# A change to a kernel

A Trainium2 kernel in Tile for eight cores. Each change is traced through the code before it is run; then its result is given, and at the end why.

## The inputs

From the reference program:

~~~python
kernel_name = 'mk_sandwich_d1_jaxref_r8_1482c4'
_drawn_inputs = setup_float32
def setup_float32(seed: int=0):
    np.random.seed(seed)
    _w = jnp.asarray
    def _L0_attn_setup():
        import jax, jax.numpy as jnp
        import numpy as np
        B, N, E = (2, 256, 256)
        H, D = (16, 128)
        BASE = 10000.0
        def rope(t, offset=0):
            d = t.shape[-1]
            pos = jnp.arange(t.shape[1], dtype=jnp.float32) + offset
            inv = BASE ** (-jnp.arange(0, d, 2, dtype=jnp.float32) / d)
            ang = pos[:, None] * inv[None, :]
            cos = jnp.cos(ang)[None, :, None, :]
            sin = jnp.sin(ang)[None, :, None, :]
            t1, t2 = (t[..., :d // 2], t[..., d // 2:])
            return jnp.concatenate([t1 * cos - t2 * sin, t2 * cos + t1 * sin], axis=-1)
        key = jax.random.key(0)
        ks = jax.random.split(key, 6)
        s = lambda k, shape, fan: jax.random.normal(k, shape, jnp.float32) / np.sqrt(fan)
        return {'x': jax.random.normal(ks[0], (B, N, E), jnp.float32), 'Wq': s(ks[1], (H * D, E), E), 'Wkv': s(ks[2], (2 * D, E), E), 'Wkvh': s(ks[3], (2 * H, E), E), 'Wg': s(ks[4], (2 * H, E), E), 'Wout': s(ks[5], (E, H * D), H * D)}
    _L0_attn_in = _L0_attn_setup()
    def _L0_ffn_setup():
        import jax, jax.numpy as jnp
        import numpy as np
        GROUP_SIZE = 64
        def ternary_quant(w_fp32, g=GROUP_SIZE):
            w = w_fp32.astype(jnp.bfloat16)
            w_g = w.reshape(-1, g)
            scale = jnp.clip(jnp.mean(jnp.abs(w_g), axis=-1, keepdims=True), 1e-08, None)
            q = jnp.clip(jnp.round(w_g / scale), -1, 1)
            w_hat = (q * scale).reshape(w.shape)
            return w + jax.lax.stop_gradient(w_hat - w)
        def rms_norm(x):
            eps = jnp.finfo(x.dtype).eps.astype(jnp.float32)
            xf = x.astype(jnp.float32)
            inv = jax.lax.rsqrt(jnp.mean(xf * xf, axis=-1, keepdims=True) + eps)
            return (xf * inv).astype(x.dtype)
        key = jax.random.key(0)
        k1, k2, k3 = jax.random.split(key, 3)
        B, S, D = (2, 256, 256)
        H = 4 * D
        x = jax.random.normal(k1, (B, S, D), dtype=jnp.float32).astype(jnp.bfloat16)
        w_gate_up = jax.random.normal(k2, (2 * H, D), dtype=jnp.float32) * 0.02
        w_proj = jax.random.normal(k3, (D, H), dtype=jnp.float32) * 0.02
        return {'x': x, 'w_gate_up': w_gate_up, 'w_proj': w_proj}
    _L0_ffn_in = _L0_ffn_setup()
    _d = {'L0_attn_x': _L0_attn_in['x'], 'L0_attn_Wq': _L0_attn_in['Wq'], 'L0_attn_Wkv': _L0_attn_in['Wkv'], 'L0_attn_Wkvh': _L0_attn_in['Wkvh'], 'L0_attn_Wg': _L0_attn_in['Wg'], 'L0_attn_Wout': _L0_attn_in['Wout'], 'L0_ffn_w_gate_up': _L0_ffn_in['w_gate_up'], 'L0_ffn_w_proj': _L0_ffn_in['w_proj']}
    _x0 = _d['L0_attn_x']
    _d['L0_attn_x'] = jax.random.normal(jax.random.fold_in(jax.random.key(0), 1), (16, 256, 256), dtype=_x0.dtype)
    del _x0
    return _d
def setup_float32(seed=0):
    import zlib
    import numpy as np
    out = dict(_drawn_inputs(seed))
    spreads = {}
    factors = {}
    for name, (base, spread) in spreads.items():
        noise = np.random.default_rng([zlib.crc32(name.encode()), seed]).standard_normal(out[name].shape)
        drawn = base * np.exp(spread * noise) if base else spread * noise
        out[name] = jnp.asarray(drawn.astype(out[name].dtype))
    for name, factor in factors.items():
        out[name] = (out[name] * factor).astype(out[name].dtype)
    return out
def setup_inputs():
    return {k: jnp.asarray(v).astype(jnp.bfloat16) for k, v in setup_float32(0).items()}
~~~

## The kernel

This version passes the check below.

~~~python
import numpy as np
from concourse import mybir
from concourse.masks import make_identity
BF = mybir.dt.bfloat16
F32 = mybir.dt.float32
AF = mybir.ActivationFunctionType
ALU = mybir.AluOpType
RANKS = ("core_a", "core_b", "hbm")
ALL = [list(range(8))]
B, N, E, H, D = 2, 256, 256, 16, 128
HID = 1024
T = B * N
NT = T // 128
SCALE = 1.0 / float(np.sqrt(D))
def input_shard_spec():
    return {
        "L0_attn_x": (RANKS, None, None),
        "L0_attn_Wout": (RANKS, None),
        "L0_ffn_w_gate_up": (RANKS, None),
        "L0_ffn_w_proj": (RANKS, None),
    }
def rope_tables():
    inv = (10000.0 ** (-np.arange(0, D, 2, dtype=np.float32) / np.float32(D))).astype(np.float32)
    ang = np.arange(N, dtype=np.float32)[None, :] * inv[:, None]
    cos = np.concatenate([np.cos(ang)] * 2, axis=0)
    sin = np.concatenate([np.sin(ang)] * 2, axis=0)
    return np.stack([cos, cos, sin, sin], axis=1).astype(np.float32)
def kernel(tc, ins, outs):
    nc = tc.nc
    import ml_dtypes
    x_d = ins["L0_attn_x"]
    wq_d, wkv_d, wkvh_d, wg_d = (ins["L0_attn_" + k] for k in ("Wq", "Wkv", "Wkvh", "Wg"))
    wout_d, gu_d, wp_d = ins["L0_attn_Wout"], ins["L0_ffn_w_gate_up"], ins["L0_ffn_w_proj"]
    out_d = outs[0]
    tables = nc.inline_tensor(rope_tables().astype(ml_dtypes.bfloat16), name="rope_tables")
    from contextlib import ExitStack
    with ExitStack() as es:
        const = es.enter_context(tc.tile_pool(name="const", bufs=1))
        duo = es.enter_context(tc.tile_pool(name="duo", bufs=2))
        work = es.enter_context(tc.tile_pool(name="work", bufs=3))
        small = es.enter_context(tc.tile_pool(name="small", bufs=4))
        psA = es.enter_context(tc.psum_pool(name="psA", bufs=2))
        psS = es.enter_context(tc.psum_pool(name="psS", bufs=2))
        psO = es.enter_context(tc.psum_pool(name="psO", bufs=3))
        psT = es.enter_context(tc.psum_pool(name="psT", bufs=1))
        pp = es.enter_context(tc.tile_pool(name="pp", bufs=6))
        x_sb = const.tile([128, NT, E], BF, name="x_sb")
        for b in range(B):
            (nc.sync, nc.scalar)[b].dma_start(
                out=x_sb[:, 2 * b : 2 * b + 2, :], in_=x_d[b, :, :].rearrange("(t p) e -> p t e", p=128)
            )
        wq_all = const.tile([128, 8, 2 * E], BF, name="wq_all")
        wq_sb = []
        for i in range(4):
            w = wq_all[:, 2 * i : 2 * i + 2, :].rearrange("p a (c e) -> p (a c) e", e=E)
            nc.sync.dma_start(
                out=w, in_=wq_d[i * 512 : (i + 1) * 512, :].rearrange("(s p) e -> p s e", p=128)
            )
            wq_sb.append(w)
        wkv_sb = const.tile([128, 2, E], BF, name="wkv_sb")
        nc.scalar.dma_start(out=wkv_sb[:], in_=wkv_d[:, :].rearrange("(s p) e -> p s e", p=128))
        wgh_sb = const.tile([64, E], BF, name="wgh_sb")
        nc.scalar.dma_start(out=wgh_sb[0:32, :], in_=wg_d[:, :])
        nc.scalar.dma_start(out=wgh_sb[32:64, :], in_=wkvh_d[:, :])
        ident = const.tile([128, 128], BF, name="ident")
        make_identity(nc, ident[:])
        identf = const.tile([32, 32], F32, name="identf")
        make_identity(nc, identf[:])
        nhalf = const.tile([128, NT], F32, name="nhalf")
        nc.vector.memset(nhalf[:], -0.5)
        ones_b = const.tile([128, 1], BF, name="ones_b")
        nc.vector.memset(ones_b[:], 1.0)
        zeros = const.tile([32, N], F32, name="zeros")
        nc.vector.memset(zeros[:], 0.0)
        tab = const.tile([128, 4, N], BF, name="tab")
        nc.gpsimd.dma_start(out=tab[:], in_=tables[:, :, :])
        cos2 = tab[:, 0:2, :].rearrange("p b n -> p (b n)")
        sin2 = tab[:, 2:4, :].rearrange("p b n -> p (b n)")
        wcat = const.tile([128, 12, 64], BF, name="wcat")
        wcf = wcat[:].rearrange("p g f -> p (g f)")
        nc.gpsimd.dma_start(
            out=wcf[:, 0:512].rearrange("p (s e) -> p s e", s=2), in_=gu_d[:, :].rearrange("(s p) e -> p s e", p=128)
        )
        nc.gpsimd.dma_start(out=wcf[:, 512:768], in_=wp_d[:, :].rearrange("e (j f) -> (e j) f", j=4))
        wo_sb = const.tile([128, 512], BF, name="wo_sb")
        nc.gpsimd.dma_start(out=wo_sb[:], in_=wout_d[:, :].rearrange("e (j f) -> (e j) f", j=4))
        def rsqrt(v, out):
            nc.gpsimd.tensor_tensor(out, v, nhalf[:, 0 : v.shape[1]], op=ALU.pow)
        def stats_of(src, nm, eps):
            st = small.tile([128, 6], F32, name=nm + "_st")
            nc.vector.bn_stats(st[:], src)
            mv = small.tile([128, 2], F32, name=nm + "_mv")
            nc.vector.bn_aggr(mv[:], st[:])
            r = small.tile([128, 1], F32, name=nm + "_r")
            if eps is not None:
                nc.vector.tensor_scalar(r[:], mv[:, 1:2], eps, None, op0=ALU.add)
                rsqrt(r[:], r[:])
            return mv, r
        xn = const.tile([128, NT, E], BF, name="xn")
        xnT = const.tile([128, 2, T], BF, name="xnT")
        for b in range(B):
            mv = small.tile([128, 2, 2], F32, name="mv0")
            for j in range(2):
                st = small.tile([128, 6], F32, name="st0")
                nc.vector.bn_stats(st[:], x_sb[:, 2 * b + j, :])
                nc.vector.bn_aggr(mv[:, j, :], st[:])
            r0 = small.tile([128, 2], F32, name="r0")
            nc.vector.tensor_scalar(r0[:], mv[:, :, 1], 1e-5, None, op0=ALU.add)
            rsqrt(r0[:], r0[:])
            pt = psT.tile([128, 2, N], BF, name="pt")
            for j in range(2):
                t = 2 * b + j
                nc.vector.tensor_scalar(
                    xn[:, t, :], x_sb[:, t, :], mv[:, j, 0:1], r0[:, j : j + 1], op0=ALU.subtract, op1=ALU.mult
                )
                for k in range(2):
                    nc.tensor.transpose(
                        pt[:, k, j * 128 : (j + 1) * 128], xn[:, t, k * 128 : (k + 1) * 128], ident[:]
                    )
            nc.vector.tensor_copy(xnT[:, :, b * N : (b + 1) * N], pt[:])
        wkvT = const.tile([128, 2, 256], BF, name="wkvT")
        wkS = const.tile([128, 2, 128], BF, name="wkS")
        wghT = const.tile([128, 2, 64], BF, name="wghT")
        p1 = psA.tile([128, 2, 512], BF, name="pa")
        for k in range(2):
            nc.tensor.transpose(p1[:, k, 256:320], wgh_sb[:, k * 128 : (k + 1) * 128], ident[0:64, 0:64])
        for s in range(2):
            for k in range(2):
                nc.tensor.transpose(
                    p1[:, k, s * 128 : (s + 1) * 128], wkv_sb[:, s, k * 128 : (k + 1) * 128], ident[:]
                )
        nc.scalar.copy(wghT[:], p1[:, :, 256:320])
        nc.scalar.copy(wkvT[:], p1[:, :, 0:256])
        nc.scalar.mul(wkS[:, :, 0:64], p1[:, :, 64:128], -1.0)
        nc.scalar.copy(wkS[:, :, 64:128], p1[:, :, 0:64])
        wqT = [const.tile([128, 2, 512], BF, name=f"wqT{i}") for i in range(4)]
        def wq_chunk(i):
            pq = psS.tile([128, 2, 512], BF, name="ps")
            for k in range(2):
                for s in range(4):
                    nc.tensor.transpose(
                        pq[:, k, s * 128 : (s + 1) * 128], wq_sb[i][:, s, k * 128 : (k + 1) * 128], ident[:]
                    )
            nc.scalar.copy(wqT[i][:], pq[:])
        pg = psO.tile([32, T], F32, name="po")
        for k in range(2):
            nc.tensor.matmul(pg[:], wghT[:, k, 0:32], xnT[:, k, :], start=k == 0, stop=k == 1)
        ph = psO.tile([32, T], F32, name="po")
        for k in range(2):
            nc.tensor.matmul(ph[:], wghT[:, k, 32:64], xnT[:, k, :], start=k == 0, stop=k == 1)
        sg = const.tile([32, T], F32, name="sg")
        nc.scalar.activation(sg[:], pg[:], AF.Tanh, scale=0.5)
        nc.vector.tensor_scalar(sg[:], sg[:], 0.5, 0.5, op0=ALU.mult, op1=ALU.add)
        dec = const.tile([32, T], F32, name="dec")
        kw = const.tile([32, T], F32, name="kw")
        khT = const.tile([32, T], F32, name="khT")
        kh = const.tile([128, NT, 16], F32, name="kh")
        vh = const.tile([128, NT, 16], F32, name="vh")
        for b in range(B):
            nc.vector.memset(dec[:, b * N : b * N + 1], 1.0)
        def heads_scalars(b):
            o = b * N
            nc.vector.tensor_tensor_scan(
                dec[:, o + 1 : o + N], sg[:, o : o + N - 1], zeros[:, 0 : N - 1], 1.0, op0=ALU.mult, op1=ALU.add
            )
            nc.vector.tensor_tensor(kw[:, o : o + N], ph[:, o : o + N], dec[:, o : o + N], op=ALU.mult)
            nc.vector.tensor_tensor_scan(
                khT[:, o : o + N], kw[:, o : o + N], zeros[:], 0.0, op0=ALU.add, op1=ALU.add
            )
            pk = psO.tile([128, 2, 32], F32, name="po")
            for j in range(2):
                nc.tensor.transpose(pk[:, j, :], khT[:, o + j * 128 : o + (j + 1) * 128], identf[:])
            nc.vector.tensor_scalar(kh[:, 2 * b : 2 * b + 2, :], pk[:, :, 0:16], SCALE, None, op0=ALU.mult)
            nc.vector.tensor_copy(vh[:, 2 * b : 2 * b + 2, :], pk[:, :, 16:32])
        heads_scalars(0)
        kpb = const.tile([128, T], BF, name="kpb")
        ksb = const.tile([128, T], BF, name="ksb")
        for w, dst in ((wkvT, kpb), (wkS, ksb)):
            p_ = psA.tile([128, T], F32, name="pa")
            for k in range(2):
                nc.tensor.matmul(p_[:], w[:, k, 0:128], xnT[:, k, :], start=k == 0, stop=k == 1)
            nc.scalar.copy(dst[:], p_[:])
        kr = const.tile([128, 2, T], BF, name="kr")
        for i, (u, w, op) in enumerate(((cos2, sin2, ALU.add), (sin2, cos2, ALU.subtract))):
            ta = work.tile([128, T], BF, name="ta")
            tb = work.tile([128, T], BF, name="tb")
            nc.vector.tensor_tensor(ta[:], kpb[:], u, op=ALU.mult)
            nc.vector.tensor_tensor(tb[:], ksb[:], w, op=ALU.mult)
            nc.vector.tensor_tensor(kr[:, i, :], ta[:], tb[:], op=op)
        vp = const.tile([128, NT, 128], BF, name="vp")
        pv = psO.tile([128, NT, 128], F32, name="po")
        for t in range(NT):
            for k in range(2):
                nc.tensor.matmul(
                    pv[:, t, :], xnT[:, k, t * 128 : (t + 1) * 128], wkvT[:, k, 128:256], start=k == 0, stop=k == 1
                )
        nc.scalar.copy(vp[:], pv[:])
        V = []
        for t in range(NT):
            v = const.tile([128, H, 129], BF, name=f"V{t}")
            nc.gpsimd.memset(v[:, :, 128:129], 1.0)
            V.append(v)
        def make_v(b, g):
            for t in (2 * b, 2 * b + 1):
                hs = slice(g * 4, g * 4 + 4)
                nc.gpsimd.tensor_tensor(
                    V[t][:, hs, 0:128],
                    vp[:, t, :].unsqueeze(1).to_broadcast([128, 4, 128]),
                    vh[:, t, hs].unsqueeze(2).to_broadcast([128, 4, 128]),
                    op=ALU.mult,
                )
        qc = const.tile([128, H, T], BF, name="qc")
        qs = const.tile([128, H, T], BF, name="qs")
        def q_head(h):
            pq = psA.tile([128, T], F32, name="pa")
            for k in range(2):
                nc.tensor.matmul(
                    pq[:], wqT[h // 4][:, k, (h % 4) * 128 : (h % 4 + 1) * 128], xnT[:, k, :], start=k == 0, stop=k == 1
                )
            qb = work.tile([128, T], BF, name="qb")
            nc.scalar.copy(qb[:], pq[:])
            nc.vector.tensor_tensor(qc[:, h, :], qb[:], cos2, op=ALU.mult)
            nc.vector.tensor_tensor(qs[:, h, :], qb[:], sin2, op=ALU.mult)
        FW = 512 + 256 + 512
        mine = const.tile([128, FW], BF, name="mine")
        every = const.tile([128, 8, FW], BF, name="every")
        def weights_prep():
            asum = small.tile([128, 12], F32, name="asum")
            nc.vector.tensor_reduce(
                asum[:], wcat[:], axis=mybir.AxisListType.X, op=ALU.add, apply_absolute_value=True
            )
            gs = small.tile([128, 12], BF, name="gs")
            nc.vector.tensor_scalar(gs[:], asum[:], 1.0 / 64, 1e-8, op0=ALU.mult, op1=ALU.max)
            thr = small.tile([128, 12], F32, name="thr")
            nc.vector.tensor_scalar(thr[:], gs[:], 257.0 / 512, None, op0=ALU.mult)
            nthr = small.tile([128, 12], F32, name="nthr")
            nc.vector.tensor_scalar(nthr[:], gs[:], -257.0 / 512, None, op0=ALU.mult)
            qp = const.tile([128, 12, 64], BF, name="qp")
            qn = const.tile([128, 12, 64], BF, name="qn")
            thr_b = thr[:].unsqueeze(2).to_broadcast([128, 12, 64])
            nthr_b = nthr[:].unsqueeze(2).to_broadcast([128, 12, 64])
            gs_b = gs[:].unsqueeze(2).to_broadcast([128, 12, 64])
            nc.vector.tensor_tensor(qp[:], wcat[:], thr_b, op=ALU.is_gt)
            nc.vector.tensor_tensor(qn[:], wcat[:], nthr_b, op=ALU.is_lt)
            nc.gpsimd.tensor_tensor(qp[:], qp[:], qn[:], op=ALU.subtract)
            nc.gpsimd.tensor_tensor(qp[:], qp[:], gs_b, op=ALU.mult)
            nc.gpsimd.tensor_tensor(qp[:], qp[:], wcat[:], op=ALU.subtract)
            nc.gpsimd.tensor_tensor(qp[:], qp[:], wcat[:], op=ALU.add)
            qf = qp[:].rearrange("p g f -> p (g f)")
            pw = psT.tile([128, 8, 128], BF, name="pt")
            for s in range(2):
                for k in range(2):
                    nc.tensor.transpose(
                        pw[:, k * 2 + s, :], qf[:, s * 256 + k * 128 : s * 256 + (k + 1) * 128], ident[:]
                    )
            for i in range(2):
                nc.tensor.transpose(pw[:, 4 + i, :], qf[:, 512 + i * 128 : 512 + (i + 1) * 128], ident[:])
            nc.vector.tensor_copy(mine[:, 0:512], pw[:, 0:4, :])
            for i in range(2):
                nc.vector.tensor_copy(
                    mine[:, 512:768].rearrange("p (j i e) -> p i j e", i=2, e=32)[:, i],
                    pw[:, 4 + i, :].rearrange("p (e j) -> p j e", j=4),
                )
        def wout_prep():
            po = psT.tile([128, 8, 128], BF, name="pt")
            for i in range(4):
                nc.tensor.transpose(po[:, i, :], wo_sb[:, i * 128 : (i + 1) * 128], ident[:])
            for i in range(4):
                nc.vector.tensor_copy(
                    mine[:, 768:1280].rearrange("p (j i e) -> p i j e", i=4, e=32)[:, i],
                    po[:, i, :].rearrange("p (e j) -> p j e", j=4),
                )
        def weights_gather():
            with tc.collective(replica_groups=ALL, shared_outs=[every[:]], sems=1) as cc:
                cc.remote_dma_broadcast_einops(every[:], mine[:], remote_sem=cc.sems[0], repeat="R p f -> S p R f")
                cc.wait_inc(cc.sems[0], 16, acquire=[every[:]])
        oT = const.tile([128, H, T], BF, name="oT")
        rec = const.tile([128, B, 2, H], F32, name="rec")
        GROUPS = [(0, 3), (3, 6), (6, 9), (9, 12), (12, 15), (15, 16)]
        def attention(b, before_head):
            t0, t1 = 2 * b, 2 * b + 1
            n0 = b * N
            o_sb = [duo.tile([128, H, D], BF, name="o_sb") for _ in range(2)]
            for lo, hi in GROUPS:
                pos = [psO.tile([128, 3, 129], F32, name="po") for _ in range(2)]
                for h in range(lo, hi):
                    before_head(h)
                    ps = psS.tile([128, 384], F32, name="ps")
                    for k in range(2):
                        q = (qc, qs)[k]
                        nc.tensor.matmul(
                            ps[:, 0:256], kr[:, k, n0 : n0 + 128], q[:, h, n0 : n0 + 256], start=k == 0, stop=k == 1
                        )
                    for k in range(2):
                        q = (qc, qs)[k]
                        nc.tensor.matmul(
                            ps[:, 256:384], kr[:, k, n0 + 128 : n0 + 256], q[:, h, n0 + 128 : n0 + 256],
                            start=k == 0, stop=k == 1,
                        )
                    p = pp.tile([128, 3, 128], BF, name="p")
                    nc.scalar.activation(p[:, 0:2, :], ps[:, 0:256], AF.Exp, scale=kh[:, t0, h : h + 1])
                    nc.scalar.activation(p[:, 2, :], ps[:, 256:384], AF.Exp, scale=kh[:, t1, h : h + 1])
                    nc.gpsimd.affine_select(
                        out=p[:, 0:3:2, :], in_=p[:, 0:3:2, :], pattern=[[0, 2], [1, 128]],
                        compare_op=ALU.is_ge, fill=0.0, base=0, channel_multiplier=-1,
                    )
                    j = h - lo
                    nc.tensor.matmul(pos[0][:, j, :], p[:, 0, :], V[t0][:, h, :], start=True, stop=True)
                    nc.tensor.matmul(pos[1][:, j, :], p[:, 1, :], V[t0][:, h, :], start=True, stop=False)
                    nc.tensor.matmul(pos[1][:, j, :], p[:, 2, :], V[t1][:, h, :], start=False, stop=True)
                n = hi - lo
                for c in range(2):
                    nc.vector.reciprocal(rec[:, b, c, lo:hi], pos[c][:, 0:n, 128])
                    nc.vector.tensor_tensor(
                        o_sb[c][:, lo:hi, :],
                        pos[c][:, 0:n, 0:128],
                        rec[:, b, c, lo:hi].unsqueeze(2).to_broadcast([128, n, 128]),
                        op=ALU.mult,
                    )
                    done = hi // 8 * 8
                    for g in range(lo // 8, done // 8):
                        t = 2 * b + c
                        pt = psT.tile([128, 8, 128], BF, name="pt")
                        for j in range(8):
                            nc.tensor.transpose(pt[:, j, :], o_sb[c][:, g * 8 + j, :], ident[:])
                        nc.scalar.copy(oT[:, g * 8 : (g + 1) * 8, t * 128 : (t + 1) * 128], pt[:])
        x2 = const.tile([128, NT, E], F32, name="x2")
        x2nT = const.tile([128, 2, T], BF, name="x2nT")
        woutT = every[:, :, 768:1280].rearrange("p r (h e) -> p h r e", e=32)
        wpT = every[:, :, 512:768].rearrange("p r (c e) -> p c r e", e=32)
        gath = [wq_all[:], qc[:, 0:8, :]]
        fin = const.tile([128, NT, E], BF, name="fin")
        def post(b):
            for t in (2 * b, 2 * b + 1):
                py = psO.tile([128, 8, 32], F32, name="po")
                for h in range(H):
                    nc.tensor.matmul(
                        py[:], oT[:, h, t * 128 : (t + 1) * 128], woutT[:, h], start=h == 0, stop=h == H - 1
                    )
                pyf = py[:].rearrange("p r e -> p (r e)")
                mv, r = stats_of(pyf, "l1", 1e-5)
                tmp = work.tile([128, E], F32, name="l1t")
                nc.vector.tensor_scalar(tmp[:], pyf, mv[:, 0:1], r[:], op0=ALU.subtract, op1=ALU.mult)
                nc.vector.tensor_tensor(x2[:, t, :], tmp[:], x_sb[:, t, :], op=ALU.add)
                mv, r = stats_of(x2[:, t, :], "l2", 1e-5)
                x2n = work.tile([128, E], BF, name="x2n")
                nc.vector.tensor_scalar(x2n[:], x2[:, t, :], mv[:, 0:1], r[:], op0=ALU.subtract, op1=ALU.mult)
                pt = psT.tile([128, 2, 128], BF, name="pt")
                for k in range(2):
                    nc.tensor.transpose(pt[:, k, :], x2n[:, k * 128 : (k + 1) * 128], ident[:])
                nc.scalar.copy(x2nT[:, :, t * 128 : (t + 1) * 128], pt[:])
            sl = slice(b * N, (b + 1) * N)
            hT = duo.tile([128, 8, N], BF, name="hT")
            hsq = duo.tile([128, 8, N], BF, name="hsq")
            for c in range(8):
                pgu = psA.tile([128, 2, N], F32, name="pa")
                for u in range(2):
                    row = u * HID + c * 128
                    r, off = row // 256, row % 256
                    for k in range(2):
                        nc.tensor.matmul(
                            pgu[:, u, :], every[:, r, k * 256 + off : k * 256 + off + 128], x2nT[:, k, sl],
                            start=k == 0, stop=k == 1,
                        )
                th = work.tile([128, N], F32, name="th")
                nc.scalar.activation(th[:], pgu[:, 0, :], AF.Tanh, scale=0.5)
                s2 = work.tile([128, N], F32, name="s2")
                nc.vector.scalar_tensor_tensor(s2[:], th[:], 1.0, pgu[:, 0, :], op0=ALU.add, op1=ALU.mult)
                nc.vector.tensor_tensor(hT[:, c, :], s2[:], pgu[:, 1, :], op=ALU.mult)
                nc.gpsimd.tensor_tensor(hsq[:, c, :], hT[:, c, :], hT[:, c, :], op=ALU.mult)
            for t in (2 * b, 2 * b + 1):
                ts_ = slice((t % 2) * 128, (t % 2 + 1) * 128)
                py = psO.tile([128, 8, 32], F32, name="po")
                for c in range(8):
                    nc.tensor.matmul(py[:], hT[:, c, ts_], wpT[:, c], start=c == 0, stop=c == 7)
                pss = psT.tile([128, 1], F32, name="pt")
                for c in range(8):
                    nc.tensor.matmul(pss[:], hsq[:, c, ts_], ones_b[:], start=c == 0, stop=c == 7)
                pyf = py[:].rearrange("p r e -> p (r e)")
                mv, r = stats_of(pyf, "l3", None)
                ms = small.tile([128, 1], F32, name="ms")
                nc.vector.tensor_scalar(
                    ms[:], pss[:], 1e-5 / HID, 4e-5 * float(np.finfo(np.float32).eps), op0=ALU.mult, op1=ALU.add
                )
                nc.vector.tensor_tensor(ms[:], ms[:], mv[:, 1:2], op=ALU.add)
                rsqrt(ms[:], r[:])
                tmp = work.tile([128, E], F32, name="l3t")
                nc.vector.tensor_scalar(tmp[:], pyf, mv[:, 0:1], r[:], op0=ALU.subtract, op1=ALU.mult)
                nc.vector.tensor_tensor(fin[:, t, :], tmp[:], x2[:, t, :], op=ALU.add)
        def send(b):
            with tc.collective(replica_groups=ALL, shared_outs=[gath[b]], sems=1) as cc:
                cc.remote_dma_broadcast_einops(
                    gath[b], fin[:, 2 * b : 2 * b + 2, :].rearrange("p t e -> p (t e)"),
                    remote_sem=cc.sems[0], repeat="R p f -> S p R f",
                )
                cc.wait_inc(cc.sems[0], 16, acquire=[gath[b]])
            ov = out_d[:, :, :].rearrange("(r b) (t p) e -> b p r t e", b=2, p=128)
            for half in range(2):
                for t in range(2):
                    nc.sync.dma_start(
                        out=ov[b][:, half * 4 : half * 4 + 4, t, :],
                        in_=gath[b][:, half * 4 : half * 4 + 4, t * E : (t + 1) * E],
                    )
        def b0_head(h):
            if h % 4 == 0:
                make_v(0, h // 4)
            if h + 1 < H:
                q_head(h + 1)
            if h % 4 == 2 and h < 12:
                wq_chunk(h // 4 + 1)
            if h == 6:
                wout_prep()
            if h == 8:
                weights_prep()
            if h == 10:
                weights_gather()
            if h == 11:
                heads_scalars(1)
        def b1_head(h):
            if h % 4 == 0:
                make_v(1, h // 4)
        wq_chunk(0)
        q_head(0)
        attention(0, b0_head)
        post(0)
        send(0)
        attention(1, b1_head)
        post(1)
        send(1)
~~~

## The check

Each version is built for the chip and then run in the instruction-level simulator with its race detector on. The run must end, and the outputs must be finite and agree with the reference within bounds. A version can fail by a data race, a semaphore race, a deadlock, NaN or inf, wrong values, a read of memory that it has not written, or a refusal by the build. The simulator fills memory that was never written with NaN and refuses most reads of bytes that still belong to an earlier tile. Tile gives a tile its slot at its first write; tiles of one tag take their slots in the order in which the code first writes them, while other ready work may be reordered; a deadlock over slots is found when the kernel is built.

## Change 1, to the kernel above

~~~diff
--- before.py
+++ after.py
@@ -49,10 +49,10 @@
             (nc.sync, nc.scalar)[b].dma_start(
                 out=x_sb[:, 2 * b : 2 * b + 2, :], in_=x_d[b, :, :].rearrange("(t p) e -> p t e", p=128)
             )
-        wq_all = const.tile([128, 8, 2 * E], BF, name="wq_all")
+        wq_all = const.tile([128, 16, E], BF, name="wq_all")
         wq_sb = []
         for i in range(4):
-            w = wq_all[:, 2 * i : 2 * i + 2, :].rearrange("p a (c e) -> p (a c) e", e=E)
+            w = wq_all[:, 4 * i : 4 * i + 4, :]
             nc.sync.dma_start(
                 out=w, in_=wq_d[i * 512 : (i + 1) * 512, :].rearrange("(s p) e -> p s e", p=128)
             )
@@ -86,6 +86,10 @@
         nc.gpsimd.dma_start(out=wo_sb[:], in_=wout_d[:, :].rearrange("e (j f) -> (e j) f", j=4))
         def rsqrt(v, out):
             nc.gpsimd.tensor_tensor(out, v, nhalf[:, 0 : v.shape[1]], op=ALU.pow)
+        def bias_of(mv, r, nm):
+            nb = small.tile([128, 1], F32, name=nm + "_nb")
+            nc.vector.tensor_scalar(nb[:], mv[:, 0:1], r[:], -1.0, op0=ALU.mult, op1=ALU.mult)
+            return nb
         def stats_of(src, nm, eps):
             st = small.tile([128, 6], F32, name=nm + "_st")
             nc.vector.bn_stats(st[:], src)
@@ -200,15 +204,16 @@
             v = const.tile([128, H, 129], BF, name=f"V{t}")
             nc.gpsimd.memset(v[:, :, 128:129], 1.0)
             V.append(v)
-        def make_v(b, g):
-            for t in (2 * b, 2 * b + 1):
-                hs = slice(g * 4, g * 4 + 4)
-                nc.gpsimd.tensor_tensor(
-                    V[t][:, hs, 0:128],
-                    vp[:, t, :].unsqueeze(1).to_broadcast([128, 4, 128]),
-                    vh[:, t, hs].unsqueeze(2).to_broadcast([128, 4, 128]),
-                    op=ALU.mult,
-                )
+        def v_dve(t, h):
+            nc.vector.tensor_scalar(V[t][:, h, 0:128], vp[:, t, :], vh[:, t, h : h + 1], None, op0=ALU.mult)
+        def v_pool(t, g):
+            hs = slice(g * 4, g * 4 + 4)
+            nc.gpsimd.tensor_tensor(
+                V[t][:, hs, 0:128],
+                vp[:, t, :].unsqueeze(1).to_broadcast([128, 4, 128]),
+                vh[:, t, hs].unsqueeze(2).to_broadcast([128, 4, 128]),
+                op=ALU.mult,
+            )
         qc = const.tile([128, H, T], BF, name="qc")
         qs = const.tile([128, H, T], BF, name="qs")
         def q_head(h):
@@ -242,10 +247,10 @@
             gs_b = gs[:].unsqueeze(2).to_broadcast([128, 12, 64])
             nc.vector.tensor_tensor(qp[:], wcat[:], thr_b, op=ALU.is_gt)
             nc.vector.tensor_tensor(qn[:], wcat[:], nthr_b, op=ALU.is_lt)
-            nc.gpsimd.tensor_tensor(qp[:], qp[:], qn[:], op=ALU.subtract)
-            nc.gpsimd.tensor_tensor(qp[:], qp[:], gs_b, op=ALU.mult)
-            nc.gpsimd.tensor_tensor(qp[:], qp[:], wcat[:], op=ALU.subtract)
-            nc.gpsimd.tensor_tensor(qp[:], qp[:], wcat[:], op=ALU.add)
+            nc.vector.tensor_tensor(qp[:], qp[:], qn[:], op=ALU.subtract)
+            nc.vector.tensor_tensor(qp[:], qp[:], gs_b, op=ALU.mult)
+            nc.vector.tensor_tensor(qp[:], qp[:], wcat[:], op=ALU.subtract)
+            nc.vector.tensor_tensor(qp[:], qp[:], wcat[:], op=ALU.add)
             qf = qp[:].rearrange("p g f -> p (g f)")
             pw = psT.tile([128, 8, 128], BF, name="pt")
             for s in range(2):
@@ -271,105 +276,138 @@
                     po[:, i, :].rearrange("p (e j) -> p j e", j=4),
                 )
         def weights_gather():
-            with tc.collective(replica_groups=ALL, shared_outs=[every[:]], sems=1) as cc:
+            with tc.collective(replica_groups=ALL, shared_outs=[every[:]], sems=1, stream="w") as cc:
                 cc.remote_dma_broadcast_einops(every[:], mine[:], remote_sem=cc.sems[0], repeat="R p f -> S p R f")
                 cc.wait_inc(cc.sems[0], 16, acquire=[every[:]])
-        oT = const.tile([128, H, T], BF, name="oT")
         rec = const.tile([128, B, 2, H], F32, name="rec")
         GROUPS = [(0, 3), (3, 6), (6, 9), (9, 12), (12, 15), (15, 16)]
-        def attention(b, before_head):
+        oT = [const.tile([128, H, 128], BF, name=f"oT{t}") for t in range(NT)]
+        o_sb = [const.tile([128, H, D], BF, name=f"o_sb{c}") for c in range(2)]
+        def scores(out, b, m, h, n, w):
+            for k in range(2):
+                nc.tensor.matmul(
+                    out, kr[:, k, b * N + m * 128 : b * N + (m + 1) * 128],
+                    (qc, qs)[k][:, h, b * N + n : b * N + n + w], start=k == 0, stop=k == 1,
+                )
+        def causal(ap, cnt):
+            nc.gpsimd.affine_select(
+                out=ap, in_=ap, pattern=[[0, cnt], [1, 128]], compare_op=ALU.is_ge, fill=0.0, base=0,
+                channel_multiplier=-1,
+            )
+        def normalise(b, c, pos, lo, hi):
+            n = hi - lo
+            t = 2 * b + c
+            nc.vector.reciprocal(rec[:, b, c, lo:hi], pos[:, 0:n, 128])
+            nc.vector.tensor_tensor(
+                o_sb[c][:, lo:hi, :],
+                pos[:, 0:n, 0:128],
+                rec[:, b, c, lo:hi].unsqueeze(2).to_broadcast([128, n, 128]),
+                op=ALU.mult,
+            )
+            for g in range(lo // 8, hi // 8):
+                pt = psT.tile([128, 8, 128], BF, name="pt")
+                for j in range(8):
+                    nc.tensor.transpose(pt[:, j, :], o_sb[c][:, g * 8 + j, :], ident[:])
+                nc.scalar.copy(oT[t][:, g * 8 : (g + 1) * 8, :], pt[:])
+        def attention_both(b, before_head):
             t0, t1 = 2 * b, 2 * b + 1
-            n0 = b * N
-            o_sb = [duo.tile([128, H, D], BF, name="o_sb") for _ in range(2)]
             for lo, hi in GROUPS:
                 pos = [psO.tile([128, 3, 129], F32, name="po") for _ in range(2)]
                 for h in range(lo, hi):
                     before_head(h)
                     ps = psS.tile([128, 384], F32, name="ps")
-                    for k in range(2):
-                        q = (qc, qs)[k]
-                        nc.tensor.matmul(
-                            ps[:, 0:256], kr[:, k, n0 : n0 + 128], q[:, h, n0 : n0 + 256], start=k == 0, stop=k == 1
-                        )
-                    for k in range(2):
-                        q = (qc, qs)[k]
-                        nc.tensor.matmul(
-                            ps[:, 256:384], kr[:, k, n0 + 128 : n0 + 256], q[:, h, n0 + 128 : n0 + 256],
-                            start=k == 0, stop=k == 1,
-                        )
+                    scores(ps[:, 0:256], b, 0, h, 0, 256)
+                    scores(ps[:, 256:384], b, 1, h, 128, 128)
                     p = pp.tile([128, 3, 128], BF, name="p")
                     nc.scalar.activation(p[:, 0:2, :], ps[:, 0:256], AF.Exp, scale=kh[:, t0, h : h + 1])
                     nc.scalar.activation(p[:, 2, :], ps[:, 256:384], AF.Exp, scale=kh[:, t1, h : h + 1])
-                    nc.gpsimd.affine_select(
-                        out=p[:, 0:3:2, :], in_=p[:, 0:3:2, :], pattern=[[0, 2], [1, 128]],
-                        compare_op=ALU.is_ge, fill=0.0, base=0, channel_multiplier=-1,
-                    )
+                    causal(p[:, 0:3:2, :], 2)
                     j = h - lo
                     nc.tensor.matmul(pos[0][:, j, :], p[:, 0, :], V[t0][:, h, :], start=True, stop=True)
                     nc.tensor.matmul(pos[1][:, j, :], p[:, 1, :], V[t0][:, h, :], start=True, stop=False)
                     nc.tensor.matmul(pos[1][:, j, :], p[:, 2, :], V[t1][:, h, :], start=False, stop=True)
-                n = hi - lo
                 for c in range(2):
-                    nc.vector.reciprocal(rec[:, b, c, lo:hi], pos[c][:, 0:n, 128])
-                    nc.vector.tensor_tensor(
-                        o_sb[c][:, lo:hi, :],
-                        pos[c][:, 0:n, 0:128],
-                        rec[:, b, c, lo:hi].unsqueeze(2).to_broadcast([128, n, 128]),
-                        op=ALU.mult,
-                    )
-                    done = hi // 8 * 8
-                    for g in range(lo // 8, done // 8):
-                        t = 2 * b + c
-                        pt = psT.tile([128, 8, 128], BF, name="pt")
-                        for j in range(8):
-                            nc.tensor.transpose(pt[:, j, :], o_sb[c][:, g * 8 + j, :], ident[:])
-                        nc.scalar.copy(oT[:, g * 8 : (g + 1) * 8, t * 128 : (t + 1) * 128], pt[:])
+                    normalise(b, c, pos[c], lo, hi)
+        def attention_first(b, between):
+            t0 = 2 * b
+            for lo, hi in GROUPS:
+                between(lo)
+                pos = psO.tile([128, 3, 129], F32, name="po")
+                ps = psS.tile([128, 3, 128], F32, name="ps")
+                p = pp.tile([128, 3, 128], BF, name="p")
+                for h in range(lo, hi):
+                    scores(ps[:, h - lo, :], b, 0, h, 0, 128)
+                    nc.scalar.activation(p[:, h - lo, :], ps[:, h - lo, :], AF.Exp, scale=kh[:, t0, h : h + 1])
+                causal(p[:, 0 : hi - lo, :], hi - lo)
+                for h in range(lo, hi):
+                    nc.tensor.matmul(pos[:, h - lo, :], p[:, h - lo, :], V[t0][:, h, :], start=True, stop=True)
+                normalise(b, 0, pos, lo, hi)
+        def attention_second(b, between):
+            t0, t1 = 2 * b, 2 * b + 1
+            for lo, hi in GROUPS:
+                between(lo)
+                pos = psO.tile([128, 3, 129], F32, name="po")
+                for h in range(lo, hi):
+                    ps = psS.tile([128, 2, 128], F32, name="ps")
+                    p = pp.tile([128, 3, 128], BF, name="p")
+                    for m in range(2):
+                        scores(ps[:, m, :], b, m, h, 128, 128)
+                    for m in range(2):
+                        nc.scalar.activation(p[:, m, :], ps[:, m, :], AF.Exp, scale=kh[:, (t0, t1)[m], h : h + 1])
+                    causal(p[:, 1:2, :], 1)
+                    for m in range(2):
+                        nc.tensor.matmul(
+                            pos[:, h - lo, :], p[:, m, :], V[(t0, t1)[m]][:, h, :], start=m == 0, stop=m == 1
+                        )
+                normalise(b, 1, pos, lo, hi)
         x2 = const.tile([128, NT, E], F32, name="x2")
-        x2nT = const.tile([128, 2, T], BF, name="x2nT")
+        fin = const.tile([128, NT, E], BF, name="fin")
         woutT = every[:, :, 768:1280].rearrange("p r (h e) -> p h r e", e=32)
         wpT = every[:, :, 512:768].rearrange("p r (c e) -> p c r e", e=32)
-        gath = [wq_all[:], qc[:, 0:8, :]]
-        fin = const.tile([128, NT, E], BF, name="fin")
-        def post(b):
-            for t in (2 * b, 2 * b + 1):
-                py = psO.tile([128, 8, 32], F32, name="po")
-                for h in range(H):
-                    nc.tensor.matmul(
-                        py[:], oT[:, h, t * 128 : (t + 1) * 128], woutT[:, h], start=h == 0, stop=h == H - 1
-                    )
-                pyf = py[:].rearrange("p r e -> p (r e)")
-                mv, r = stats_of(pyf, "l1", 1e-5)
-                tmp = work.tile([128, E], F32, name="l1t")
-                nc.vector.tensor_scalar(tmp[:], pyf, mv[:, 0:1], r[:], op0=ALU.subtract, op1=ALU.mult)
-                nc.vector.tensor_tensor(x2[:, t, :], tmp[:], x_sb[:, t, :], op=ALU.add)
-                mv, r = stats_of(x2[:, t, :], "l2", 1e-5)
-                x2n = work.tile([128, E], BF, name="x2n")
-                nc.vector.tensor_scalar(x2n[:], x2[:, t, :], mv[:, 0:1], r[:], op0=ALU.subtract, op1=ALU.mult)
-                pt = psT.tile([128, 2, 128], BF, name="pt")
-                for k in range(2):
-                    nc.tensor.transpose(pt[:, k, :], x2n[:, k * 128 : (k + 1) * 128], ident[:])
-                nc.scalar.copy(x2nT[:, :, t * 128 : (t + 1) * 128], pt[:])
-            sl = slice(b * N, (b + 1) * N)
-            hT = duo.tile([128, 8, N], BF, name="hT")
-            hsq = duo.tile([128, 8, N], BF, name="hsq")
-            for c in range(8):
-                pgu = psA.tile([128, 2, N], F32, name="pa")
+        nb1 = {}
+        def wout_ln(t, dst):
+            py = psO.tile([128, 8, 32], F32, name="po")
+            for h in range(H):
+                nc.tensor.matmul(py[:], oT[t][:, h, :], woutT[:, h], start=h == 0, stop=h == H - 1)
+            pyf = py[:].rearrange("p r e -> p (r e)")
+            mv, r = stats_of(pyf, "l1", 1e-5)
+            nc.vector.scalar_tensor_tensor(x2[:, t, :], pyf, r[:], x_sb[:, t, :], op0=ALU.mult, op1=ALU.add)
+            nb1[t] = bias_of(mv, r, "l1")
+            mv, r = stats_of(x2[:, t, :], "l2", 1e-5)
+            x2n = work.tile([128, E], BF, name="x2n")
+            nc.vector.tensor_scalar(x2n[:], x2[:, t, :], mv[:, 0:1], r[:], op0=ALU.subtract, op1=ALU.mult)
+            pt = psT.tile([128, 2, 128], BF, name="pt")
+            for k in range(2):
+                nc.tensor.transpose(pt[:, k, :], x2n[:, k * 128 : (k + 1) * 128], ident[:])
+            nc.scalar.copy(dst, pt[:])
+        def ffn(ts):
+            W = 128 * len(ts)
+            C = 256 // W
+            x2nT = duo.tile([128, 2, W], BF, name=f"x2nT{W}")
+            for i, t in enumerate(ts):
+                wout_ln(t, x2nT[:, :, i * 128 : (i + 1) * 128])
+            hT = duo.tile([128, 8, W], BF, name=f"hT{W}")
+            hsq = duo.tile([128, 8, W], BF, name=f"hsq{W}")
+            for c0 in range(0, 8, C):
+                pgu = psA.tile([128, 2, C, W], F32, name="pa")
                 for u in range(2):
-                    row = u * HID + c * 128
-                    r, off = row // 256, row % 256
-                    for k in range(2):
-                        nc.tensor.matmul(
-                            pgu[:, u, :], every[:, r, k * 256 + off : k * 256 + off + 128], x2nT[:, k, sl],
-                            start=k == 0, stop=k == 1,
-                        )
-                th = work.tile([128, N], F32, name="th")
-                nc.scalar.activation(th[:], pgu[:, 0, :], AF.Tanh, scale=0.5)
-                s2 = work.tile([128, N], F32, name="s2")
-                nc.vector.scalar_tensor_tensor(s2[:], th[:], 1.0, pgu[:, 0, :], op0=ALU.add, op1=ALU.mult)
-                nc.vector.tensor_tensor(hT[:, c, :], s2[:], pgu[:, 1, :], op=ALU.mult)
-                nc.gpsimd.tensor_tensor(hsq[:, c, :], hT[:, c, :], hT[:, c, :], op=ALU.mult)
-            for t in (2 * b, 2 * b + 1):
-                ts_ = slice((t % 2) * 128, (t % 2 + 1) * 128)
+                    for c in range(C):
+                        row = u * HID + (c0 + c) * 128
+                        r, off = row // 256, row % 256
+                        for k in range(2):
+                            nc.tensor.matmul(
+                                pgu[:, u, c, :], every[:, r, k * 256 + off : k * 256 + off + 128], x2nT[:, k, :],
+                                start=k == 0, stop=k == 1,
+                            )
+                th = work.tile([128, C, W], F32, name="th")
+                nc.scalar.activation(th[:], pgu[:, 0], AF.Tanh, scale=0.5)
+                s2 = work.tile([128, C, W], F32, name="s2")
+                nc.vector.scalar_tensor_tensor(s2[:], th[:], 1.0, pgu[:, 0], op0=ALU.add, op1=ALU.mult)
+                hc = hT[:, c0 : c0 + C, :]
+                nc.vector.tensor_tensor(hc, s2[:], pgu[:, 1], op=ALU.mult)
+                nc.gpsimd.tensor_tensor(hsq[:, c0 : c0 + C, :], hc, hc, op=ALU.mult)
+            for i, t in enumerate(ts):
+                ts_ = slice(i * 128, (i + 1) * 128)
                 py = psO.tile([128, 8, 32], F32, name="po")
                 for c in range(8):
                     nc.tensor.matmul(py[:], hT[:, c, ts_], wpT[:, c], start=c == 0, stop=c == 7)
@@ -384,46 +422,48 @@
                 )
                 nc.vector.tensor_tensor(ms[:], ms[:], mv[:, 1:2], op=ALU.add)
                 rsqrt(ms[:], r[:])
-                tmp = work.tile([128, E], F32, name="l3t")
-                nc.vector.tensor_scalar(tmp[:], pyf, mv[:, 0:1], r[:], op0=ALU.subtract, op1=ALU.mult)
-                nc.vector.tensor_tensor(fin[:, t, :], tmp[:], x2[:, t, :], op=ALU.add)
-        def send(b):
-            with tc.collective(replica_groups=ALL, shared_outs=[gath[b]], sems=1) as cc:
+                nb = bias_of(mv, r, "l3")
+                nc.vector.tensor_tensor(nb[:], nb[:], nb1[t][:], op=ALU.add)
+                x2b = work.tile([128, E], F32, name="x2b")
+                nc.vector.tensor_scalar(x2b[:], x2[:, t, :], nb[:], None, op0=ALU.add)
+                nc.vector.scalar_tensor_tensor(fin[:, t, :], pyf, r[:], x2b[:], op0=ALU.mult, op1=ALU.add)
+        def send(ts):
+            k = len(ts)
+            got = nc.dram_tensor(f"got{ts[0]}", [8, 128, k * E], BF)
+            with tc.collective(replica_groups=ALL, shared_outs=[got[:]], sems=1, stream=f"s{ts[0]}") as cc:
                 cc.remote_dma_broadcast_einops(
-                    gath[b], fin[:, 2 * b : 2 * b + 2, :].rearrange("p t e -> p (t e)"),
-                    remote_sem=cc.sems[0], repeat="R p f -> S p R f",
-                )
-                cc.wait_inc(cc.sems[0], 16, acquire=[gath[b]])
-            ov = out_d[:, :, :].rearrange("(r b) (t p) e -> b p r t e", b=2, p=128)
-            for half in range(2):
-                for t in range(2):
-                    nc.sync.dma_start(
-                        out=ov[b][:, half * 4 : half * 4 + 4, t, :],
-                        in_=gath[b][:, half * 4 : half * 4 + 4, t * E : (t + 1) * E],
-                    )
+                    got[:, :, :], fin[:, ts[0] : ts[0] + k, :].rearrange("p t e -> p (t e)"),
+                    remote_sem=cc.sems[0], repeat="R p f -> S R p f",
+                )
+                cc.wait_inc(cc.sems[0], 16, acquire=[got[:]])
+            ov = out_d[:, :, :].rearrange("(r b) (t p) e -> b t r p e", b=2, p=128)
+            for i, t in enumerate(ts):
+                nc.sync.dma_start(out=ov[t // 2, t % 2], in_=got[:, :, i * E : (i + 1) * E])
         def b0_head(h):
-            if h % 4 == 0:
-                make_v(0, h // 4)
             if h + 1 < H:
                 q_head(h + 1)
+            for t in range(2):
+                v_dve(t, h)
+            if h % 2 == 0:
+                v_pool(2 + (h // 2) % 2, h // 4)
             if h % 4 == 2 and h < 12:
                 wq_chunk(h // 4 + 1)
             if h == 6:
                 wout_prep()
             if h == 8:
                 weights_prep()
-            if h == 10:
+            if h == 12:
                 weights_gather()
-            if h == 11:
+            if h == 1:
                 heads_scalars(1)
-        def b1_head(h):
-            if h % 4 == 0:
-                make_v(1, h // 4)
         wq_chunk(0)
         q_head(0)
-        attention(0, b0_head)
-        post(0)
-        send(0)
-        attention(1, b1_head)
-        post(1)
-        send(1)
+        attention_both(0, b0_head)
+        attention_first(1, lambda lo: None)
+        ffn([0, 1])
+        send([0, 1])
+        attention_second(1, lambda lo: None)
+        ffn([2])
+        send([2])
+        ffn([3])
+        send([3])
~~~

### Trace

1. The hunks, in order.
   - `wq_all` becomes [128,16,E], with the same 8192 bytes per partition, and the slices become `4i:4i+4`.
   - `bias_of` adds tags `l1_nb` and `l3_nb` (small, 4 slots each).
   - `make_v` splits into `v_dve` (vector) and `v_pool` (gpsimd).
   - Four `qp` operations move from gpsimd to vector.
   - Collectives gain `stream=` names.
   - `oT` splits into four tiles. `o_sb` becomes two const tiles.
   - Attention splits into both/first/second, still using tags `po`, `ps`, `p`, `pt`.
   - `post` becomes `wout_ln` plus `ffn(ts)`, with tags `x2nT256/128`, `hT256/128`, `hsq256/128`.
   - LayerNorm biases are deferred through `nb1`.
   - `send` gathers into DRAM tensors `got0`, `got2`, `got3`.
   - `b0_head` gets a new order.

2. `wq_all`: the old rearrange of [2,512] into [4,256] gave row 2i·512 = i·1024. The new row 4i·256 is the same. The gather no longer writes this tile, so its later reuse disappears.

3. V writes. `b0_head(h)` writes V0 and V1 at head h on vector before head h's matmuls. For `v_pool(2 + (h//2)%2, h//4)`: h=0 gives (2,0), h=2 (3,0), h=4 (2,1), h=6 (3,1), h=8 (2,2), h=10 (3,2), h=12 (2,3), h=14 (3,3). All groups of V2 and V3 are covered. They need `vh[:,2:4]`, which `heads_scalars(1)` writes. That call is at h==1, but `v_pool(2,0)` is called at h=0, and `before_head(0)` runs first. So is `vh[:, 2, 0:4]` written before the read traced at h=0?

4. Writers of `vh`: the tile is `const.tile([128, NT, 16])`; the only write is `nc.vector.tensor_copy(vh[:, 2 * b : 2 * b + 2, :], pk[:, :, 16:32])` inside `heads_scalars(b)`. Before attention only `heads_scalars(0)` runs, which fills indices 0 and 1. In `b0_head(0)`: `q_head(1)`, `v_dve(0,0)`, `v_dve(1,0)`, then `h % 2 == 0` so `v_pool(2 + 0, 0)`, which reads `vh[:, 2, 0:4]`. `heads_scalars(1)` is first traced at h=1. Dependencies follow traced order, so the read at h=0 has no earlier writer for those bytes; the later copy becomes a write-after-read behind it. `V[2][:, 0:4, 0:128]` is therefore formed from memory never written, and nothing rewrites those four heads: `v_pool(2,·)` is called again only with groups 1, 2, 3. The bytes hold NaN in the simulator. At h=2, `v_pool(3,0)` follows h=1 and is sound.

5. Could another line fill it? `memset` touches only `dec`, `zeros`, `nhalf`, `ones_b` and the ones column of V. None touches `vh`. The tile itself already has its slot from the write by `heads_scalars(0)`, so the tile exists but half of it is unwritten. The read is thus of unwritten memory; left alone it would become NaN in heads 0 to 3 of token tile 2, hence in both halves of batch 1.

6. Remaining places: PSUM. Banks are psA 2, psS 2, psO 3, psT 1, which makes 8. `attention_both` holds two `po` tiles per group, and at h=1 `heads_scalars(1)` takes a third `po`, `pk`. Three slots suffice: `pk` is released by its two vector reads, which wait for no read of the group's two `po` tiles. `ps` [128,3,128] F32 is 1536 bytes, within one bank. `pgu` is [128,2,C,W] with C·W=256, so 2048 bytes, one bank.

7. Does the shared `ps` bank in `attention_first` break accumulation? For h in lo..hi each score group starts and stops before the next starts. Its `first_mm` clears only the bits, and the earlier columns keep their data, as the Trainium skill states for a zero region. In `attention_second`, `pos[:, j]` opens at m=0 and closes at m=1 with no other start in that bank between. `pgu` groups also close one at a time.

8. The deferred bias: x2 = py·r + x without the shift −mean·r, a per-row constant. The second LayerNorm subtracts its own row mean, and variance is unaffected, so `x2n` agrees. At the end `nb` = −mean3·r3 + `nb1[t]` is added to x2, giving the full residual. `nb1` slots: two live in `ffn([0,1])`, against 4 in `small`. `bias_of` reads `r` after `rsqrt(ms, r)`, the right order.

9. FFN indices: W=128, C=2, c0=0: rows 0 and 128 for u=0, giving r=0 with off 0 and 128; u=1 gives r=4. At c0=6, c=1, u=1: row 1920, r=7, off 128. `x2nT[:, k, :]` has W columns, matching the output.

10. `o_sb` is reused across batches. The second writes at heads lo..hi wait on the transposes that read them, through tracked tile accesses. `oT[t]` is separate for each t. `weights_gather` at h==12 follows `wout_prep` and `weights_prep`, so all of `mine` is written.

11. `send`: `got` is [8,128,k·E] and `repeat="S R p f"` is ordered to match. `ov[t//2, t%2]` is [r,p,e], matching `got[:, :, i*E:(i+1)*E]`. How the collective treats DRAM destinations and `stream` names is not in the printed lines.

12. SBUF: removing one `oT` of 16 KiB is balanced by four of 4 KiB. `o_sb` goes from two duo slots of 4 KiB to two const tiles, the same. The hT/hsq additions are 2 tags × 2 slots × 2 KiB = 8 KiB, and `x2nT` goes from 2 KiB to 3 KiB in total. The removed `l1t` and `l3t` free 6 KiB while `x2b` takes 3 KiB. Growth is small.

13. Weighing. The read of `vh[:, 2, 0:4]` at h=0 ahead of `heads_scalars(1)` at h=1 is certain on every schedule, because traced order makes the later write wait for it. It would be met early, in the first attention head, well before any collective. The simulator fills such bytes with NaN, so the symptom could be named NaN, but the defect is a read of memory not yet written, and that should be how it is reported first. No other place traced gives an earlier failure.

Verdict before the run: it reads memory that it has not written, or goes out of bounds (chance of passing: 4 in 100).

### Result

The version read memory that it had not written, or went out of bounds.

~~~text
concourse.bass_interp.WorkerFailure: Worker process crashed during simulation: 1 (exit code 1), 2 (exit code 1), 3 (exit code 1), 4 (exit code 1), 5 (exit code 1), 6 (exit code 1), 7 (exit code 1), 8 (exit code 1)
Worker 1 raised RuntimeError: Attempt to read data for sbuf tensor vh_226 (id: 40) accessed memory that's uninitialized
(The other workers' errors are in this exception's `raised`, and on stderr.)
~~~

## Trying a fix

Steps 3 and 4 found it: `vh_226` (id: 40) is the tile `vh`, read by `v_pool(2, 0)` at head 0 while `heads_scalars(1)` stands at head 1. Worker 1 reports it, and all eight crashed. The scalars must come first inside head 0.

~~~diff
--- before.py
+++ after.py
@@ -441,4 +441,6 @@
                 nc.sync.dma_start(out=ov[t // 2, t % 2], in_=got[:, :, i * E : (i + 1) * E])
         def b0_head(h):
+            if h == 0:
+                heads_scalars(1)
             if h + 1 < H:
                 q_head(h + 1)
@@ -455,6 +457,4 @@
             if h == 12:
                 weights_gather()
-            if h == 1:
-                heads_scalars(1)
         wq_chunk(0)
         q_head(0)
~~~

Every `v_pool` call now follows the write of `vh[:, 2:4]`. The `po` count holds: `ph` is freed by its last read before `pk` is written, and `pk` comes ahead of both `pos` tiles. SBUF use is unchanged, and the version already built. What remains open is hidden behind the first fault: the gathers into `got0`, `got2` and `got3`, whose count of 16 suits a destination that is not Shared, and their streams. Chance of passing: 85 in 100.

The patched version passed the check.

The run confirms that the early `heads_scalars(1)` supplies `vh[:, 2:4]`, and no second fault showed in the gathers; the patched version was not run on a chip. This cures the fault. The whole change stays, though `pk`'s work now stands ahead of head 0's own. "The scalars must come first inside head 0" is too strong: a call before `attention_both(0, b0_head)` precedes the same reads.

## Why change 1 failed

The rule comes from the code's order: a read depends only on writes issued before it in the program, so the later copy into `vh[:, 2:4]` is ordered behind it. Before the change, indices 2 and 3 were read only by `make_v(1, ...)`, in batch 1's attention, after the call at `h == 11`.

By the code a chip would be harmed too (not run): `V[2]` would hold heads 0 to 3 scaled by leftover SBUF bytes.

The trace in hindsight. Steps 3 and 4 decided it: the schedule of `v_pool` by hand, then the single writer of `vh`. Both hold. Recounted: eight `v_pool` calls cover groups 0 to 3 of tiles 2 and 3; the PSUM pools sum to 8 banks; row 1920 gives r = 7 and off 128; the added `hT128` and `hsq128` slots come to 8 KiB, `x2nT` goes from 2 to 3 KiB, and dropping `l1t` with `l3t` frees 6 KiB.

Step 11 left open how `send` treats a DRAM destination and `stream` names. The patched version keeps `send` as it stands, as it does the shared `ps` bank and the deferred bias, so the check has no objection to them.

The patched version moves `pk` ahead of the first group's `po` tiles, so it does not test step 6's slot count at h = 1. The failing version does, since it reached the simulator and a slot deadlock is found at the build. Step 6 is right that three slots suffice but leaves out `ph`, which holds a `po` slot until `heads_scalars(1)` has read it; `pk` can then take that slot.

To carry over. When a change moves a producer call or any of its consumers, list which index each consumer reads and confirm that a call writing that index stands earlier in program order. In a per-head callback that means before the loop, in a previous trip, or earlier in the same trip, so the first trips need the closest look.
